# A change to a kernel

A Trainium2 kernel in Tile. Each change is traced through the code before it is run; then its result is given, and at the end why.

## The inputs

From the reference program:

~~~python
kernel_name = 'mk_perceiver_d1_seqx_r2_0d6eca'
~~~

The reference program's inputs, by name, type and shape:

~~~text
x: float32 [1, 256, 512]
ctx_1024: float32 [1, 25088, 512]
L0_xattn_Wq: float32 [512, 512]
L0_xattn_bq: float32 [512]
L0_xattn_Wk: float32 [512, 512]
L0_xattn_bk: float32 [512]
L0_xattn_Wv: float32 [512, 512]
L0_xattn_bv: float32 [512]
L0_attn_w_in: float32 [1536, 512]
L0_attn_kernel_offsets: float32 [16, 16]
L0_attn_kernel_amplitudes: float32 [16, 16]
L0_attn_kernel_sharpness: float32 [16, 16]
L0_ffn_Wg: float32 [512, 8]
L0_ffn_W1: float32 [8, 512, 1024]
L0_ffn_W2: float32 [8, 512, 1024]
L0_ffn_W3: float32 [8, 1024, 512]
~~~

## The kernel

This version passes the check below. Parts that the changes do not touch are left out, as marked.

~~~python
import math
from contextlib import ExitStack
import concourse.bass as bass
import concourse.tile as tile
from concourse import mybir
from concourse.masks import make_identity
F32 = mybir.dt.float32
FR = mybir.dt.float32r
F16 = mybir.dt.float16
BF16 = mybir.dt.bfloat16
U16 = mybir.dt.uint16
I32 = mybir.dt.int32
# ... lines 13 to 15 left out
PSUM = bass.MemoryType.PSUM
DRAM = bass.MemoryType.DRAM
D = 512
P = 128
SB = 896
# ... lines 21 to 26 stand in the diff
    mv = pool.tile([P, 2], F32, tag="ln_mv", name="ln_mv")
    if st is None:
        st = pool.tile([P, 6], F32, tag="ln_st", name="ln_st")
        nc.vector.bn_stats(st, x)
    nc.vector.bn_aggr(mv, st)
    rs = pool.tile([P, 1], F32, tag="ln_rs", name="ln_rs")
    nc.scalar.activation(rs, mv[:, 1:2], AF.Sqrt, bias=eps[:, 0:1])
    nc.vector.reciprocal(rs, rs)
    nc.vector.tensor_scalar(out, x, mv[:, 0:1], rs[:, 0:1], op0=ALU.subtract, op1=ALU.mult)
def xattn(nc, tc, a, xb, nsb, eps, idf, rd, ctp, nxt):
    KL, VL, CL, XL, ML = 4, 4, 12, 3, 2
    ctx16 = a["ctx_1024"][0].bitcast(U16).rearrange("(n two) d -> two n d", two=2)
    with ExitStack() as ctx:
        w = ctx.enter_context(tc.tile_pool(name="w", bufs=1))
        dram = ctx.enter_context(tc.tile_pool(name="qd", bufs=1, space=DRAM))
        sb = ctx.enter_context(tc.tile_pool(name="xa", bufs=2))
        ps = ctx.enter_context(tc.tile_pool(name="xa_ps", bufs=1, space=PSUM))
        qd = dram.tile([P, 8, 2, P], F32, name="qd")
        wk = w.tile([P, 2, 4, D], FR, name="wk")
        wv = w.tile([P, 2, 4, D], FR, name="wv")
        bk = w.tile([P, 4], F32, name="bk")
        bq = w.tile([P, 4], F32, name="bq")
        qs = w.tile([P, 8, 2, P], FR, name="qs")
        wraw = ctp.tile([P, 3, 4, D], F32, tag="ct", bufs=2, name="wraw")
# ... lines 51 to 54 left out
        def psum():
            return ps.tile([P, 512], F32, tag="kv", bufs=3, name="kv_ps")
        def small():
            return sb.tile([P, D], F32, tag="v", bufs=15, name="small")
        def transposed(name, emit):
            for dt in range(4):
                p = ps.tile([P, 512], F32, tag="kv", bufs=3, name="tp")
                for et in range(4):
                    nc.tensor.transpose(p[:, et * P:et * P + P],
                                        wraw[:, WI[name], et, dt * P:dt * P + P], idf)
                emit(dt, p)
        def split_to(dst):
            def emit(dt, p):
                nc.scalar.copy(dst[:, 0, dt, :], p)
# ... lines 69 to 77 left out
        def setup_q():
# ... lines 79 to 81 left out
            xh = [small() for _ in range(2)]
            for i in range(2):
                layernorm(nc, sb, xb[:, i, :], xh[i], eps)
            wq = [small() for _ in range(4)]
            transposed("L0_xattn_Wq", lambda dt, p: (nc.vector.tensor_copy if dt % 2 else nc.scalar.copy)(wq[dt], p))
            xt = [small() for _ in range(2)]
            for i in range(2):
                p = ps.tile([P, 512], F32, tag="kv", bufs=3, name="tp")
                for dt in range(4):
                    nc.tensor.transpose(p[:, dt * P:dt * P + P], xh[i][:, dt * P:dt * P + P], idf)
# ... lines 92 to 94 left out
            st = [[sb.tile([P, 2, 2, P], FR, tag="v", bufs=15, name="st") for _ in range(2)] for _ in range(2)]
            for et in range(4):
                p = ps.tile([P, 512], F32, tag="kv", bufs=3, name="q_ps")
                for dt in range(4):
                    nc.tensor.matmul(p[:, :256], lhsT=wq[dt][:, et * P:et * P + P],
                                     rhs=xt[dt // 2][:, 256 * (dt % 2):256 * (dt % 2) + 256],
                                     start=(dt == 0), stop=(dt == 3))
                qf = sb.tile([P, HALF], F32, tag="klo", bufs=2, name="qf")[:, :256]
                nc.vector.tensor_scalar(qf, p[:, :256], -0.125, bq[:, et:et + 1], op0=ALU.mult, op1=ALU.add)
                for i in range(2):
                    d = st[i][et // 2][:, et % 2]
                    f = qf[:, i * P:i * P + P]
                    nc.scalar.copy(d[:, 0, :], f)
# ... lines 108 to 119 left out
        NU = 16 * nsb
        units = [(u // (8 * nsb), (u // 8) % nsb, u % 8) for u in range(NU)]
        planes = {}
        xs = {}
        cts = {}
        tk = {}
        vt = {}
# ... lines 127 to 134 left out
        def ct_load(n):
            g, r = n // (2 * nsb), n % (2 * nsb)
            x = sb.tile([P, 8, HALF], U16, tag="x16", bufs=1, name="x16")
            nc.sync.dma_start_transpose(x, ctx16[g, r * HALF:r * HALF + HALF, :])
            xs[n] = x
        def ct_move(n):
            x = xs.pop(n)
            pl = sb.tile([P, 2, 4, HALF], U16, tag="pl16", bufs=2, name="pl16")
# ... lines 143 to 146 left out
        def ct_words(n, k):
            s, half = n // 2, n % 2
            if half == 0 and k == 0:
                cts[s] = ctp.tile([P, 2, 4, SB], FR, tag="ct", bufs=2, name="ct")
            pl = planes[n]
            c32 = sb.tile([P, HALF], F32, tag="c32", bufs=2, name="c32")
# ... lines 153 to 155 left out
            if k == 3:
                del planes[n]
            return cts[s][:, :, k, half * HALF:half * HALF + HALF], c32
        def ct_hi(c, c32):
            nc.scalar.copy(c[:, 0], c32)
        def ct_lo(c, c32):
            nc.vector.tensor_sub(c[:, 1], c32, c[:, 0].bitcast(F32))
        def k_mm(m, half):
            s, et = m // 4, m % 4
            if half == 0:
                tk[2 * m] = sb.tile([P, SB], FR, tag="tk", bufs=4, name="tk")
                tk[2 * m + 1] = sb.tile([P, SB], FR, tag="tk", bufs=4, name="tk")
            c = cts[s]
            h0 = half * HALF
            p = ps.tile([P, 512], F32, tag="kv", bufs=3, name="kps")[:, :HALF]
            n = 0
            for dt in range(4):
                for wi, ci in ((0, 0), (0, 1), (1, 0)):
                    nc.tensor.matmul(p, lhsT=wk[:, wi, dt, et * P:et * P + P],
                                     rhs=c[:, ci, dt, h0:h0 + HALF],
# ... lines 176 to 178 left out
        def k_out(m, half, p):
            et = m % 4
            h0 = half * HALF
            ta = tk[2 * m][:, h0:h0 + HALF]
            tb = tk[2 * m + 1][:, h0:h0 + HALF]
            hi = sb.tile([P, HALF], FR, tag="khi", bufs=2, name="khi")
            lo = sb.tile([P, HALF], FR, tag="klo", bufs=2, name="klo")
            nc.scalar.activation(hi, p, AF.Identity, bias=bk[:, et:et + 1])
            nc.vector.scalar_tensor_tensor(lo, p, bk[:, et:et + 1], hi.bitcast(F32),
                                           op0=ALU.add, op1=ALU.subtract)
# ... lines 189 to 191 left out
        def v_mm(gidx, k):
            s, g = gidx // 2, gidx % 2
            c = cts[s]
            p = ps.tile([P, 512], F32, tag="kv", bufs=3, name="vps")[:, :256]
# ... lines 196 to 203 left out
        def v_out(gidx, k, p):
            v = sb.tile([P, 4, 2, 64], FR, tag="v", bufs=15, name="v")
            vt[(gidx, k)] = v
            p = p.rearrange("p (h e) -> p h e", h=4)
            nc.scalar.copy(v[:, :, 0, :], p)
            nc.vector.tensor_sub(v[:, :, 1, :], p, v[:, :, 0, :].bitcast(F32))
# ... lines 210 to 216 stand in the diff
                                     rhs=t[:, half * HALF:half * HALF + HALF],
                                     start=(i == 0), stop=(i == 1))
            if (g, s) == (0, nsb - 1):
                nc.sync.dma_start(qs[:, j].bitcast(F32), qd[:, j])
            return p
        def s_max(u, p):
# ... lines 223 to 229 stand in the diff
                nc.vector.tensor_scalar(nm, mx, PSHIFT, negm[j][:, 0:1], op0=ALU.add, op1=ALU.min)
            old, negm[j] = negm.get(j), nm
            return old, nm
        def s_exp(u, p, old, nm):
            g, s, j = units[u]
            if s > 0:
                al = sb.tile([P, 1], F32, tag="al", bufs=6, name="al")
                nc.scalar.activation(al, old, AF.Exp, bias=nm[:, 0:1], scale=-1.0)
                alpha[u] = al
            pt = sb.tile([P, 2, HALF], F32, tag="p", bufs=1, name="p")
            rs = sb.tile([P, 1], F32, tag="rs", bufs=6, name="rs")
            nc.scalar.activation(pt, p, AF.Exp, bias=nm[:, 0:1], scale=-1.0, accum_out=rs)
# ... lines 242 to 252 left out
        def pt_cast(u, part):
            pq = Pt[u]
            if part == 0:
                PT[u] = sb.tile([P, NT, 2, P], FR, tag="pt", bufs=1, name="pt")
            k0, k1 = ((0, 4), (4, 7))[part]
            nc.scalar.copy(PT[u][:, k0:k1].rearrange("p t i q -> p i t q"), pq[:, :, k0:k1, :])
            if part == 1:
                del Pt[u]
        def av_mm(u):
# ... lines 262 to 270 stand in the diff
                    del vt[(gi, k)]
            return p
        def o_lo(p):
            o1 = sb.tile([P, P], F32, tag="o1", bufs=2, name="o1")
            nc.scalar.copy(o1, p[:, 128:256])
# ... lines 276 to 283 stand in the diff
            g, s, j = units[u]
            if (s, j) == (0, 0):
                accs[g] = sb.tile([P, 8, P], F32, tag="acc", bufs=1, name="acc")
                lsum[g] = sb.tile([P, 8], F32, tag="l", bufs=2, name="l")
            acc, l = accs[g], lsum[g]
            rs = rsum.pop(u)
            if s == 0:
                nc.vector.tensor_copy(acc[:, j, :], p)
                nc.gpsimd.tensor_copy(l[:, j:j + 1], rs)
            else:
                al = alpha.pop(u)
                nc.vector.scalar_tensor_tensor(acc[:, j, :], acc[:, j, :], al[:, 0:1], p,
# ... lines 296 to 316 stand in the diff
            if 0 <= u + 1 < NU:
                sp = s_mm(u + 1)
            if 0 <= u - 1 < NU:
                op = av_mm(u - 1)
            if 0 <= u + 1 < NU:
                om = s_max(u + 1, sp)
            if 0 <= u - 1 < NU:
                o1 = o_lo(op)
            if 0 <= u + 1 < NU:
                pt = s_exp(u + 1, sp, *om)
            if 0 <= u - 1 < NU:
                o_sum(op, o1)
            v = u + CL
            ct = v >= 0 and v // 4 < NH
            if ct:
                c = ct_words(v // 4, v % 4)
                ct_hi(*c)
            if 0 <= u + 1 < NU:
# ... lines 335 to 337 left out
                ct_load(n)
            if ct:
                ct_lo(*c)
            m = (u + KL) // 2
# ... lines 342 to 352 stand in the diff
            if v + ML >= 0 and (v + ML) % 4 == 0 and n < NH:
                ct_move(n)
            gidx, r = (u + VL) // 4, (u + VL) % 4
            if u + VL >= 0 and gidx < NU // 4:
                vs = [v_mm(gidx, 2 * r)]
                if vsplit[r] == 2:
                    v_out(*vs.pop())
                    vs.append(v_mm(gidx, 2 * r + 1))
# ... lines 361 to 387 stand in the diff
            if u == -2:
                setup_q()
                tisa_table(nc, a, lambda shape: sb.tile(shape, F32, tag="ti%d" % shape[-1],
                                                          bufs=3 if shape[-1] == 2 else 1, name="ti"),
                           small, psum, rd)
            slot(u)
        E = mybir.EngineType
# ... lines 395 to 400 stand in the diff
                   allow_small_or_imprecise_dtypes=True)
    off, shp, amp = (small([P, 2]) for _ in range(3))
    for src, dst in (("offsets", off), ("sharpness", shp), ("amplitudes", amp)):
        nc.gpsimd.dma_start(dst, a["L0_attn_kernel_" + src].rearrange("(t h) k -> (h k) t", t=2),
                            allow_slow_non_contiguous=True)
    own = small([P, 8])
    nc.vector.memset(own, 1.0)
    nc.gpsimd.affine_select(out=own, in_=own, pattern=[[-16, 8]], compare_op=ALU.is_ge,
                            fill=0.0, base=0, channel_multiplier=1)
    nc.gpsimd.affine_select(out=own, in_=own, pattern=[[16, 8]], compare_op=ALU.is_ge,
                            fill=0.0, base=15, channel_multiplier=-1)
    sel = small([P, 2, 16])
    nc.vector.memset(sel, 0.0)
    for t in range(2):
        nc.vector.tensor_scalar_mul(sel[:, t, 8 * t:8 * t + 8], own, amp[:, t:t + 1])
# ... lines 416 to 418 left out
    p = psum()[:16]
    for t in range(2):
        e = mid()
        nc.scalar.activation(e, rel, AF.Square, bias=off[:, t:t + 1])
        nc.scalar.activation(e, e, AF.Exp, scale=shp[:, t:t + 1])
        nc.tensor.matmul(p, lhsT=sel[:, t, :], rhs=e, start=(t == 0), stop=(t == 1))
    tab = mid()[:16]
# ... lines 426 to 455 stand in the diff
        self.xk[t], self.xq[t] = small(), small()
        p = psum()
        for dt in range(4):
            nc.tensor.matmul(p[:, dt * P:dt * P + P], lhsT=xh[:, dt * P:dt * P + P], rhs=self.rev,
                             start=True, stop=True)
        nc.vector.tensor_copy(self.xk[t], p)
        p = psum()
# ... lines 463 to 491 stand in the diff
            return ps.tile([P, 512], F32, tag=tag, bufs=bufs, name=tag)
        def small():
            return sb.tile([P, D], F32, tag="tmp", bufs=4, name="tmp")
        bias = {}
        def load_bias(i, g):
            b = bias[i, g] = sb.tile([P, 4, 2, P], F32, tag="bias", bufs=4, name="bias")
            for t in range(2):
                par, at = (1, 0) if i == t else (0, i)
                first = self.rd.offset + 4 * g * D + 256 * par + at
                nc.sync.dma_start(b[:, :, t, :], bass.AP(tensor=self.rd.tensor, offset=first,
                                                         ap=[[1, P], [D, 4], [1, P]]))
        for g in range(4):
            load_bias(0, g)
        rs = gate.sb.tile([P, 2, 16], F32, name="rs")
        scale = float(1.0 / 32.0 ** 0.5)
        def logits(i, hp):
            p = bank().rearrange("p (n j) -> p n j", n=2)
# ... lines 509 to 513 left out
        def soft(i, hp, p):
            lg = sb.tile([P, 2, 256], F32, tag="lg", bufs=4, name="lg_s")
            b = bias[i, hp // 2].rearrange("p h t q -> p h (t q)")[:, 2 * (hp % 2):2 * (hp % 2) + 2, :]
            nc.vector.scalar_tensor_tensor(lg, p, -scale, b, op0=ALU.mult, op1=ALU.subtract)
            mn = sb.tile([P, 2], F32, tag="mn", bufs=4, name="mn")
            nc.vector.tensor_reduce(mn, lg, axis=AX.X, op=ALU.min)
            for n, h in enumerate((2 * hp, 2 * hp + 1)):
                nc.scalar.activation(lg[:, n, :], lg[:, n, :], AF.Exp, bias=mn[:, n:n + 1], scale=-1.0,
                                     accum_out=rs[:, i, h:h + 1])
            return i, hp, lg
        def turn(i, hp, lg):
            pt = bank("pt", 2).rearrange("p (n t q) -> p n t q", n=2, t=2)
            for n in range(2):
                for t in range(2):
                    nc.tensor.transpose(pt[:, n, t, :], lg[:, n, t * P:t * P + P], self.idf)
            pts = sb.tile([P, 2, 2, P], F32, tag="pts", bufs=3, name="pts")
            nc.scalar.copy(pts, pt)
            return i, hp, pts
        def out(i, hp, pts):
            half = hp // 4
            if hp % 4 == 0:
                o[i, half] = bank("o", 2)
# ... lines 536 to 539 left out
        def fin(i, half, t):
            s = slice(256 * half, 256 * half + 256)
            t = t[:, :256].rearrange("p (h d) -> p h d", h=8)
            nc.vector.tensor_mul(t, o[i, half][:, :256].rearrange("p (h d) -> p h d", h=8),
                                 rs[:, i, 8 * half:8 * half + 8].rearrange("p (h u) -> p h u", u=1)
                                 .to_broadcast([P, 8, 32]))
            nc.vector.tensor_add(self.xb[:, i, s], self.xb[:, i, s], t.rearrange("p h d -> p (h d)"))
            gate.stats(i, half)
        o = {}
# ... lines 549 to 567 stand in the diff
                pa.append(soft(*new))
            if n >= 3:
                i, hp, _ = pb[0]
                out(*pb.pop(0))
                if hp % 4 == 3:
                    half = slice(2 * hp - 6, 2 * hp + 2)
                    nc.vector.reciprocal(rs[:, i, half], rs[:, i, half])
                    if (i, hp) != (1, 7):
                        fin(i, hp // 4, small())
                    if (i, hp) == (0, 7):
                        gate.norm(0)
                if i == 1 and hp == 1:
                    gate.logits(0, bank)
                if i == 1 and hp == 3:
                    gate.choose(0)
        self.warm(AF.Sqrt)
        return lambda t: fin(1, 1, t)
class Gate:
    def __init__(self, nc, a, xb, eps, idf, sb):
        self.nc, self.xb, self.eps, self.idf, self.sb = nc, xb, eps, idf, sb
        self.ones = sb.tile([P, P], BF16, name="ones")
        nc.vector.memset(self.ones, 1.0)
        self.before = sb.tile([P, P], BF16, name="before")
        nc.gpsimd.affine_select(out=self.before, in_=self.ones, pattern=[[1, P]], compare_op=ALU.is_gt,
                                fill=0.0, base=0, channel_multiplier=-1)
        self.slot = sb.tile([P, 256], F32, name="slot")
        nc.gpsimd.iota(self.slot, pattern=[[1, 256]], base=1, channel_multiplier=0,
                       allow_small_or_imprecise_dtypes=True)
        self.ex = sb.tile([P, 8], F32, name="ex")
        nc.gpsimd.iota(self.ex, pattern=[[1, 8]], base=0, channel_multiplier=0, allow_small_or_imprecise_dtypes=True)
        self.lower = sb.tile([P, 8, 8], F32, name="lower")
        nc.vector.memset(self.lower, 1.0)
        nc.gpsimd.affine_select(out=self.lower, in_=self.lower,
                                pattern=[[1, 8], [-1, 8]], compare_op=ALU.is_gt,
                                fill=0.0, base=0, channel_multiplier=0)
        self.wg = sb.tile([P, 4, 8], F32, name="wg")
        nc.sync.dma_start(self.wg, a["L0_ffn_Wg"].rearrange("(t p) e -> p t e", p=P))
        self.xh = sb.tile([P, 2, D], F32, name="xh")
        self.xr = sb.tile([P, 2, 2, D], FR, name="xr")
        self.st = {}
        self.lg = sb.tile([P, 2, 8], F32, name="lg")
        self.rank = sb.tile([P, 2, 8], F32, name="rank")
        self.sel = sb.tile([P, 2, 8], BF16, name="sel")
        self.pos = sb.tile([P, 2, 8], F32, name="pos")
        self.oh = [sb.tile([P, 12, P], FR, name=f"oh{i}") for i in range(2)]
    def stats(self, i, half):
        if half == 0:
            self.st[i] = self.sb.tile([P, 2, 6], F32, tag="ln_st2", bufs=2, name="ln_st2")
        self.nc.vector.bn_stats(self.st[i][:, half, :], self.xb[:, i, 256 * half:256 * half + 256])
    def norm(self, i):
        layernorm(self.nc, self.sb, self.xb[:, i, :], self.xh[:, i, :], self.eps, self.st[i])
    def logits(self, i, bank):
        nc = self.nc
        p = bank()
        for dt in range(4):
            nc.tensor.transpose(p[:, dt * P:dt * P + P], self.xh[:, i, dt * P:dt * P + P], self.idf)
        xt = self.sb.tile([P, D], F32, tag="xt", bufs=1, name="xt")
        nc.vector.tensor_copy(xt, p)
        nc.scalar.copy(self.xr[:, 0, i], self.xh[:, i, :])
        nc.gpsimd.tensor_sub(self.xr[:, 1, i], self.xh[:, i, :], self.xr[:, 0, i].bitcast(F32))
        p = bank()
# ... lines 629 to 632 left out
    def choose(self, i):
# ... lines 634 to 636 left out
        own = lg[:, i, :].rearrange("p (e o) -> p e o", o=1).to_broadcast([P, 8, 8])
        oth = lg[:, i, :].rearrange("p (o e) -> p o e", o=1).to_broadcast([P, 8, 8])
        nc.vector.tensor_tensor(gt, oth, own, op=ALU.is_gt)
        nc.vector.tensor_tensor(ge, oth, own, op=ALU.is_ge)
# ... lines 641 to 644 left out
    def number(self, bank):
        nc, sel, sb = self.nc, self.sel, self.sb
        cp = bank()
        nc.tensor.matmul(cp[:, 0:8], lhsT=self.before, rhs=sel[:, 0, :], start=True, stop=True)
        nc.tensor.matmul(cp[:, 8:16], lhsT=self.ones, rhs=sel[:, 0, :], start=True, stop=False)
        nc.tensor.matmul(cp[:, 8:16], lhsT=self.before, rhs=sel[:, 1, :], start=False, stop=True)
        nc.vector.scalar_tensor_tensor(self.pos, cp[:, 0:16].rearrange("p (i e) -> p i e", i=2), 1.0, sel,
                                       op0=ALU.add, op1=ALU.mult)
        cn = bank()
        nc.tensor.matmul(cn[:, 0:8], lhsT=self.ones, rhs=sel[:, 0, :], start=True, stop=False)
        nc.tensor.matmul(cn[:, 0:8], lhsT=self.ones, rhs=sel[:, 1, :], start=False, stop=True)
        for e in range(2):
            self.one_hots(e)
        self.over = sb.tile([P, 8], F32, name="over")
        nc.vector.tensor_single_scalar(self.over, cn[:, 0:8], P + 0.5, op=ALU.is_gt)
    def one_hots(self, t):
        for i in range(2):
            col, at = (self.pos[:, i, t:t + 1], 0) if t < 8 else (self.pos3[:, i, t - 8:t - 7], P)
            self.nc.vector.tensor_scalar(self.oh[i][:, t, :], self.slot[:, at:at + P], col, None, op0=ALU.is_equal)
    def weights(self):
        nc, sb = self.nc, self.sb
# ... lines 666 to 676 left out
    def combine(self):
        nc, s01, w2 = self.nc, self.s01, self.w2
        nc.vector.tensor_scalar_add(w2[:, 0], w2[:, 1], 1.0)
        nc.vector.reciprocal(w2[:, 0], w2[:, 0])
# ... lines 681 to 683 left out
        for i in range(2):
            nc.vector.tensor_scalar_mul(c1, s01[:, 0, i], w2[:, 0, i:i + 1])
            nc.vector.scalar_tensor_tensor(self.comb[:, i, 0:8], s01[:, 1, i], w2[:, 1, i:i + 1], c1,
                                           op0=ALU.mult, op1=ALU.add)
    def places(self):
        nc, sb, over, comb = self.nc, self.sb, self.over, self.comb
# ... lines 690 to 694 left out
        for k in range(3):
            nc.vector.scalar_tensor_tensor(mask[:, k, :], nth, float(k), over, op0=ALU.is_equal, op1=ALU.mult)
        num = sb.tile([P, 4], F32, name="num")
        t3 = sb.tile([P, 3, 8], F32, name="t3")
        nc.vector.tensor_mul(t3, mask, self.ex.rearrange("p (o e) -> p o e", o=1).to_broadcast([P, 3, 8]))
# ... lines 700 to 709 left out
def moe(nc, tc, xb, idf, gate, loaded, at, fin, ps0, done):
    with ExitStack() as ctx:
        sb = ctx.enter_context(tc.tile_pool(name="mo", bufs=1, reuse_waits="tile"))
# ... lines 713 to 716 left out
        fin(sb.tile([P, D], F32, tag="sl", bufs=2, name="tmp"))
        gate.norm(1)
        loaded.split(2, nc.gpsimd)
        gate.logits(1, bank0)
        at.warm(AF.Exp)
        loaded.split(3, nc.gpsimd)
        gate.choose(1)
        gate.number(bank0)
        gate.weights()
        at.warm(AF.Silu)
        done()
        ps = ctx.enter_context(tc.tile_pool(name="mo_ps", bufs=1, space=PSUM, reuse_waits="tile"))
        xr, oh = gate.xr, gate.oh
# ... lines 730 to 738 stand in the diff
                        nc.tensor.matmul(p, lhsT=xr[:, k, i, dt * P:dt * P + P], rhs=oh[i][:, 2 * g:2 * g + 2, :],
                                         start=(i + k == 0), stop=(i + k == 2))
                nc.scalar.copy(xg[g][:, 0, dt, :], p)
                nc.vector.tensor_sub(xg[g][:, 1, dt, :], p, xg[g][:, 0, dt, :].bitcast(F32))
        back = sb.tile([P, 12, 2, P], FR, name="back")
        def turn_back(g):
            p = bank("t", 2).rearrange("p (t i q) -> p t i q", t=2, i=2)
            for k in range(2):
                for i in range(2):
                    nc.tensor.transpose(p[:, k, i, :], oh[i][:, 2 * g + k, :].bitcast(F32), idf)
            nc.scalar.copy(back[:, 2 * g:2 * g + 2], p)
        def places():
            gate.places()
            loaded.numbers = gate.numbers
        def three(p, x, w, first, last):
            for n, (xi, wi) in enumerate(((0, 0), (0, 1), (1, 0))):
                nc.tensor.matmul(p, lhsT=x[xi], rhs=w[wi], start=(first and n == 0), stop=(last and n == 2))
        class Tile:
# ... lines 757 to 763 stand in the diff
                for dt in range(4):
                    three(p, [xg[g][:, k, dt, s:s + P] for k in range(2)], (wh[:, dt, :], wl[:, dt, :]),
                          dt == 0, dt == 3)
                if w == 0:
                    sl = sb.tile([P, D], F32, tag="sl", bufs=2, name="sl")
                    nc.scalar.activation(sl, p, AF.Silu)
# ... lines 770 to 775 stand in the diff
                    nc.tensor.transpose(p[:, k * P:k * P + P], self.u[hh][:, k * P:k * P + P], idf)
                ut = sb.tile([P, 2, D], FR, tag="ut", bufs=2, name="ut")
                nc.scalar.copy(ut[:, 0], p)
                nc.vector.tensor_sub(ut[:, 1], p, ut[:, 0].bitcast(F32))
                self.u[hh] = ut
            def second(self, hh):
                wh, wl = loaded.take(self.t, 2, hh)
                if hh == 0:
                    self.y = bank("y", 1)
                for k in range(4):
                    three(self.y, [self.u[hh][:, n, k * P:k * P + P] for n in range(2)], (wh[:, k, :], wl[:, k, :]),
                          hh + k == 0, hh + k == 4)
                if hh == 1:
                    yr = sb.tile([P, 2, D], FR, tag="yr", bufs=2, name="yr")
                    nc.scalar.copy(yr[:, 0], self.y)
                    nc.vector.tensor_sub(yr[:, 1], self.y, yr[:, 0].bitcast(F32))
                    self.y = yr
            def spread(self):
                for i in range(2):
                    p = bank(f"o{i}", 1)
                    for n in range(2):
                        nc.tensor.matmul(p, lhsT=back[:, self.t, i, :], rhs=self.y[:, n],
                                         start=(n == 0), stop=(n == 1))
                    nc.vector.scalar_tensor_tensor(xb[:, i, :], p, gate.comb[:, i, self.t:self.t + 1], xb[:, i, :],
                                                   op0=ALU.mult, op1=ALU.add)
        def tiles(ts, extra):
# ... lines 802 to 843 stand in the diff
        self.nc, self.a, self.pool = nc, a, pool
        self.order = []
        for ts in (range(9), range(9, 11)):
            for t in ts:
                self.order += [(t, 0, 0), (t, 1, 0)] + [(t - 1, 2, 1)] * (t != ts[0])
                self.order += [(t, 0, 1), (t, 1, 1), (t, 2, 0)]
            self.order.append((ts[-1], 2, 1))
        self.raw, self.parts, self.expert = {}, {}, {}
        self.nload = self.nsplit = 0
    def load(self, n):
        while self.nload < min(n, len(self.order)):
            t, w, hh = key = self.order[self.nload]
            if t < 8:
                e = slice(t, t + 1)
# ... lines 858 to 862 left out
            if w < 2:
                src = self.a["L0_ffn_W%d" % (w + 1)][e, :, hh * D:hh * D + D].rearrange("o (t p) h -> p (o t) h", p=P)
            else:
                src = self.a["L0_ffn_W3"][e, hh * D:hh * D + D, :].rearrange("o (t p) d -> p (o t) d", p=P)
            self.raw[key] = self.pool.tile([P, 4, D], F32, tag="raw", bufs=RAWS, name="raw")
            self.nc.sync.dma_start(self.raw[key], src)
            self.nload += 1
    def split(self, n, engine=None):
        while self.nsplit < min(n, len(self.order)):
            self.load(self.nsplit + 1)
            key = self.order[self.nsplit]
            raw = self.raw.pop(key)
            part = self.out.tile([P, 2, 4, D], FR, tag="part", bufs=PARTS, name="part")
            self.nc.scalar.copy(part[:, 0], raw)
            engine = engine or (self.nc.gpsimd if self.nsplit % 3 == 2 else self.nc.vector)
            engine.tensor_sub(part[:, 1], raw, part[:, 0].bitcast(F32))
            self.parts[key] = part[:, 0], part[:, 1]
            self.nsplit += 1
    def take(self, *key):
        n = self.order.index(key)
        end = 54 if n < 54 else len(self.order)
        self.load(min(n + PARTS + RAWS, end))
        self.split(min(n + PARTS, end))
        return self.parts.pop(key)
def body(nc, tc, a, out, nsb=14, upto=3):
    with ExitStack() as ctx:
        cp = ctx.enter_context(tc.tile_pool(name="const", bufs=1))
        dr = ctx.enter_context(tc.tile_pool(name="drt", bufs=1, space=DRAM))
        idf = cp.tile([P, P], F32, name="idf")
        make_identity(nc, idf)
        eps = cp.tile([P, 1], F32, name="eps")
        nc.vector.memset(eps, 1e-5)
        xb = cp.tile([P, 2, D], F32, name="xb")
        nc.sync.dma_start(xb, a["x"].rearrange("o (p two) d -> p (o two) d", two=2))
        rd = dr.tile([16, 2, 256], F32, name="rd")
        rev = cp.tile([P, P], F32, name="rev")
        nc.vector.memset(rev, 1.0)
        nc.gpsimd.affine_select(out=rev, in_=rev, pattern=[[1, P]], compare_op=ALU.is_equal,
                                fill=0.0, base=-(P - 1), channel_multiplier=1)
        own = cp.tile([P, 4], F32, name="own")
        nc.vector.memset(own, 1.0)
        nc.gpsimd.affine_select(out=own, in_=own, pattern=[[-32, 4]], compare_op=ALU.is_ge,
                                fill=0.0, base=0, channel_multiplier=1)
        nc.gpsimd.affine_select(out=own, in_=own, pattern=[[32, 4]], compare_op=ALU.is_ge,
                                fill=0.0, base=31, channel_multiplier=-1)
        E = mybir.EngineType
        junk = cp.tile([P, 1], F32, name="junk")
# ... lines 910 to 916 stand in the diff
            gp = c2.enter_context(tc.tile_pool(name="gate", bufs=1, reuse_waits="tile"))
            gate = Gate(nc, a, xb, eps, idf, gp)
            sb = c3.enter_context(tc.tile_pool(name="at", bufs=1, reuse_waits="tile"))
            c4 = ExitStack()
            ps = c4.enter_context(tc.tile_pool(name="at_ps", bufs=1, space=PSUM, reuse_waits="tile"))
            w.load(RAWS)
            with tc.manual_schedule(engines={E.PE, E.Activation, E.DVE, E.Pool}):
                fin = at.run(tc, sb, ps, gate)
                c3.close()
                moe(nc, tc, xb, idf, gate, w, at, fin, ps, c4.close)
        nc.sync.dma_start(out.rearrange("o (p two) d -> p (o two) d", two=2), xb)
# ... lines 928 to 945 left out
~~~

## The check

Each version is built for the chip and then run in the instruction-level simulator with its race detector on. The run must end, and the outputs must be finite and agree with the reference within bounds. A version can fail by a data race, a semaphore race, a deadlock, NaN or inf, wrong values, a read of memory that it has not written, or a refusal by the build. The simulator fills memory that was never written with NaN and refuses most reads of bytes that still belong to an earlier tile. Tile gives a tile its slot at its first write; tiles of one tag take their slots in the order in which the code first writes them, while other ready work may be reordered; a deadlock over slots is found when the kernel is built. The race detector takes semaphore waits and drains, with what follows from them, as order. Queue order serves between TensorE's matmuls and transposes, except in the row-tile case below; on another engine it does not order a compute instruction's write after an earlier compute instruction's read, whatever the distance. It also counts as data races, when nothing orders them, two engines on one PSUM bank and 32-partition quadrant, reads included; two matmuls from different row tiles of one tiling mode into one bank and quadrant; and two Pool instructions in which different Q7 cores both read or both write the same 16 partitions, the cores being counted from each operand's start partition. A wait on an engine's compute instruction covers its earlier compute instructions. Most reads of SBUF or PSUM bytes last written under another tensor's name are refused, padding included.

## Change 1, to the kernel above

~~~diff
--- before.py
+++ after.py
@@ -21,6 +21,7 @@
 HALF = 448
 NT = 7
 PSHIFT = 15 * math.log(2.0)
+FILL = 1, 1
 RAWS = 7
 PARTS = 4
 def layernorm(nc, pool, x, out, eps, st=None):
@@ -210,7 +211,7 @@
         def s_mm(u):
             g, s, j = units[u]
             t = tk.pop(u)
-            p = ps.tile([P, 2, 512], F32, tag="s", bufs=1, name="s_ps")[:, :, :HALF]
+            p = ps.tile([P, 2, 512], F32, tag="s", bufs=2, name="s_ps")[:, :, :HALF]
             for half in range(2):
                 for i in range(2):
                     nc.tensor.matmul(p[:, half, :], lhsT=qs[:, j, i, :],
@@ -223,7 +224,7 @@
             g, s, j = units[u]
             mx = sb.tile([P, 1], F32, tag="mx", bufs=3, name="mx")
             nc.vector.tensor_reduce(mx, p, axis=AX.XY, op=ALU.min)
-            nm = sb.tile([P, 1], F32, tag="nm", bufs=20, name="nm")
+            nm = sb.tile([P, 1], F32, tag="nm", bufs=10, name="nm")
             if s == 0:
                 nc.vector.tensor_scalar_add(nm, mx, PSHIFT)
             else:
@@ -262,9 +263,9 @@
             g, s, j = units[u]
             t = PT.pop(u)
             gi = u // 4
-            p = ps.tile([P, 512], F32, tag="o", bufs=1, name="av_ps")[:, :256]
+            p = ps.tile([P, 512], F32, tag="o", bufs=1, name="av_ps")
             for k in range(NT):
-                nc.tensor.matmul(p, lhsT=vt[(gi, k)][:, j % 4, :, :], rhs=t[:, k, :, :],
+                nc.tensor.matmul(p[:, :256], lhsT=vt[(gi, k)][:, j % 4, :, :], rhs=t[:, k, :, :],
                                  start=(k == 0), stop=(k == NT - 1))
             if j % 4 == 3:
                 for k in range(NT):
@@ -276,8 +277,8 @@
             return o1
         def o_sum(p, o1):
             nc.vector.tensor_add(o1, p[:, 0:128], o1)
-        def ot_mm(o1):
-            p = ps.tile([P, 512], F32, tag="ot", bufs=1, name="ot_ps")[:, :P]
+        def ot_mm(p, o1):
+            p = p[:, 384:512]
             nc.tensor.transpose(p, o1, idf)
             return p
         def acc_out(u, p):
@@ -296,21 +297,20 @@
                                                op0=ALU.mult, op1=ALU.add)
                 nc.gpsimd.tensor_scalar(l[:, j:j + 1], l[:, j:j + 1], al[:, 0:1], rs[:, 0:1],
                                         op0=ALU.mult, op1=ALU.add)
-            if s == nsb - 1 and j == 7:
-                rl = sb.tile([P, 8], F32, tag="rl", bufs=1, name="rl")
-                nc.vector.reciprocal(rl, l)
-                o = acc[:, :, 0:64]
-                nc.vector.tensor_add(o, o, acc[:, :, 64:128])
-                for h in range(8):
-                    xs = xb[:, g, h * 64:h * 64 + 64]
-                    nc.vector.scalar_tensor_tensor(xs, acc[:, h, 0:64], rl[:, h:h + 1], xs,
-                                                   op0=ALU.mult, op1=ALU.add)
+            if s == nsb - 1:
+                o = acc[:, j, 0:64]
+                x = xb[:, g, j * 64:j * 64 + 64]
+                nc.vector.tensor_add(o, o, acc[:, j, 64:128])
+                nc.vector.reciprocal(l[:, j:j + 1], l[:, j:j + 1])
+                nc.vector.scalar_tensor_tensor(x, o, l[:, j:j + 1], x, op0=ALU.mult, op1=ALU.add)
+                nxt.stats(g, j)
         NH = 4 * nsb
         vsplit = (2, 2, 2, 1)
         setup_k()
         vpend = None
         def slot(u):
             nonlocal vpend
+            prepare(u)
             if vpend is not None:
                 v_out(*vpend)
                 vpend = None
@@ -342,11 +342,13 @@
             k = u + KL >= 0 and m < NU // 2
             if k:
                 kp = k_mm(m, (u + KL) % 2)
+            fill(u, FILL[0])
             if 0 <= u - 1 < NU:
-                tp = ot_mm(o1)
+                tp = ot_mm(op, o1)
                 acc_out(u - 1, tp)
             if k:
                 k_out(*kp)
+            fill(u, FILL[1])
             if 0 <= u < NU:
                 pt_cast(u, 0)
             n = (v + ML) // 4
@@ -361,27 +363,24 @@
                 vpend = vs.pop()
             if 0 <= u < NU:
                 pt_cast(u, 1)
-            ahead(u)
-        def ahead(u):
+            if u == NU - 1:
+                nxt.warm(AF.Sqrt)
+        ahead = []
+        def prepare(u):
             at = nxt
             if u == NU - 12:
                 at.load_w(ctp)
             if u == NU - 10:
                 at.norm(0, sb, small())
-            if u == NU - 6:
-                at.turn(0, small, psum)
-            if u >= NU - 4 and u < NU - 1:
-                if u == NU - 4:
-                    at.wt = ctp.tile([P, 3, 4, D], F32, tag="ct", bufs=2, name="w_in_t")
-                at.turn_w((0, 1, 2)[u - NU + 4], psum)
-            if u == NU - 1:
+            if u == NU - 4:
                 at.take(ctp)
-                at.keys(0, psum)
-                at.values(0, psum)
-            if u == NU:
-                at.queries(0, psum)
-            if u == NU - 2:
-                at.warm(AF.Sqrt)
+                ahead.extend(at.turn_w(0, psum) + [lambda: at.turn(0, small, psum)] + at.keys(0, psum) +
+                             at.turn_w(1, psum) + at.values(0, psum) + at.turn_w(2, psum) + at.queries(0, psum))
+        def fill(u, n):
+            if u >= NU - 4:
+                for f in ahead[:n]:
+                    f()
+                del ahead[:n]
         for u in range(-CL - XL, -1):
             if u == -VL - 1:
                 setup_v()
@@ -395,6 +394,7 @@
         with tc.manual_schedule(engines={E.PE, E.Activation, E.DVE}):
             for u in range(-1, NU + 2):
                 slot(u)
+            fill(NU, len(ahead))
 def tisa_table(nc, a, small, mid, psum, rd):
     rel = mid()
     nc.gpsimd.iota(rel, pattern=[[1, D]], base=-255, channel_multiplier=0,
@@ -426,30 +426,43 @@
     nc.vector.tensor_copy(tab.rearrange("h (w m) -> h m w", w=2), p.rearrange("h (m w) -> h m w", w=2))
     nc.gpsimd.dma_start(rd.rearrange("h w m -> h (w m)"), tab)
 class Attn:
-    def __init__(self, nc, a, xb, eps, idf, rev, own, junk, rd):
+    def __init__(self, nc, a, xb, eps, idf, rev, own, junk, rd, stp):
         self.nc, self.a, self.xb, self.eps, self.idf, self.rev, self.own, self.rd = nc, a, xb, eps, idf, rev, own, rd
         self.xh, self.xq, self.xk = {}, {}, {}
         self.junk = junk
+        self.st = {}
+        self.stp = stp
     def load_w(self, pool):
-        self.raw = pool.tile([P, 3, 4, D], F32, tag="ct", bufs=2, name="w_in")
+        room = pool.tile([P, 14, D], F32, tag="ct", bufs=2, name="w_in")
+        self.raw = room[:, 0:12].rearrange("p (c t) d -> p c t d", c=3)
+        self.q = room[:, 0:8].rearrange("p (t r) d -> p t r d", t=2)
+        self.k = room[:, 12:14].rearrange("p a (c q) -> p (a c) q", q=256)
         for c in range(3):
             self.nc.sync.dma_start(self.raw[:, c],
                                    self.a["L0_attn_w_in"][c * D:c * D + D].rearrange("(t p) d -> p t d", p=P))
+    def take(self, pool):
+        room = pool.tile([P, 14, D], F32, tag="ct", bufs=2, name="w_in_t")
+        self.wt = room[:, 0:12].rearrange("p (c t) d -> p c t d", c=3)
+        self.v = room[:, 12:14]
     def turn_w(self, c, psum):
-        for dt in range(4):
-            p = psum()
-            for et in range(4):
-                self.nc.tensor.transpose(p[:, et * P:et * P + P], self.raw[:, c, et, dt * P:dt * P + P], self.idf)
-            (self.nc.vector.tensor_copy if dt % 2 else self.nc.scalar.copy)(self.wt[:, c, dt, :], p)
-    def take(self, pool):
-        kqv = pool.tile([P, 12, D], F32, tag="ct", bufs=2, name="kqv")
-        self.k = kqv[:, 0:2].rearrange("p a (c q) -> p (a c) q", q=256)
-        self.v = kqv[:, 2:4]
-        self.q = kqv[:, 4:12].rearrange("p (t r) d -> p t r d", t=2)
+        def piece(k):
+            def f():
+                for dt in (2 * k, 2 * k + 1):
+                    p = psum()
+                    for et in range(4):
+                        self.nc.tensor.transpose(p[:, et * P:et * P + P], self.raw[:, c, et, dt * P:dt * P + P],
+                                                 self.idf)
+                    (self.nc.vector.tensor_copy if dt % 2 else self.nc.scalar.copy)(self.wt[:, c, dt, :], p)
+            return f
+        return [piece(k) for k in range(2)]
     def warm(self, function):
         self.nc.scalar.activation(self.junk, self.eps, function)
+    def stats(self, t, j):
+        if j == 0:
+            self.st[t] = self.stp.tile([P, 8, 6], F32, tag="st8", bufs=2, name="st8")
+        self.nc.vector.bn_stats(self.st[t][:, j, :], self.xb[:, t, 64 * j:64 * j + 64])
     def norm(self, t, pool, xh):
-        layernorm(self.nc, pool, self.xb[:, t, :], xh, self.eps)
+        layernorm(self.nc, pool, self.xb[:, t, :], xh, self.eps, self.st[t])
         self.xh[t] = xh
     def turn(self, t, small, psum):
         nc, xh = self.nc, self.xh[t]
@@ -463,29 +476,45 @@
         for dt in range(4):
             nc.tensor.transpose(p[:, dt * P:dt * P + P], xh[:, dt * P:dt * P + P], self.idf)
         nc.scalar.copy(self.xq[t], p)
-    def project(self, w, x, psum):
-        p = psum()
-        for c in range(4):
-            for dt in range(4):
-                self.nc.tensor.matmul(p[:, c * P:c * P + P], lhsT=self.wt[:, w, dt, c * P:c * P + P],
-                                      rhs=x[:, dt * P:dt * P + P], start=(dt == 0), stop=(dt == 3))
-        return p.rearrange("p (c q) -> p c q", c=4)
+    def project(self, w, x, psum, done):
+        bank = []
+        def piece(c):
+            def f():
+                if c % 2 == 0:
+                    bank.append(psum())
+                p = bank[-1]
+                for dt in range(4):
+                    self.nc.tensor.matmul(p[:, c % 2 * P:c % 2 * P + P], lhsT=self.wt[:, w, dt, c * P:c * P + P],
+                                          rhs=x()[:, dt * P:dt * P + P], start=(dt == 0), stop=(dt == 3))
+                if c % 2:
+                    done(slice(c - 1, c + 1), p[:, :256].rearrange("p (c q) -> p c q", c=2))
+            return f
+        return [piece(c) for c in range(4)]
     def keys(self, t, psum):
-        self.nc.scalar.copy(self.k[:, :, t * P:t * P + P], self.project(0, self.xk[t], psum))
+        def done(c, p):
+            self.nc.scalar.copy(self.k[:, c, t * P:t * P + P], p)
+        return self.project(0, lambda: self.xk[t], psum, done)
     def queries(self, t, psum):
-        p = self.project(2, self.xq[t], psum)
-        for r in range(4):
-            out = self.q[:, t, r].rearrange("p (c q) -> p c q", c=4)
-            if r % 2:
-                self.nc.vector.tensor_scalar_mul(out, p, self.own[:, r:r + 1])
-            else:
-                self.nc.scalar.activation(out, p, AF.Copy, scale=self.own[:, r:r + 1])
+        def done(c, p):
+            for r in range(4):
+                out = self.q[:, t, r].rearrange("p (c q) -> p c q", c=4)[:, c, :]
+                if r % 2:
+                    self.nc.vector.tensor_scalar_mul(out, p, self.own[:, r:r + 1])
+                else:
+                    self.nc.scalar.activation(out, p, AF.Copy, scale=self.own[:, r:r + 1])
+        return self.project(2, lambda: self.xq[t], psum, done)
     def values(self, t, psum):
-        p = psum()
-        for dt in range(4):
-            self.nc.tensor.matmul(p, lhsT=self.xk[t][:, dt * P:dt * P + P], rhs=self.wt[:, 1, dt, :],
-                                  start=(dt == 0), stop=(dt == 3))
-        self.nc.vector.tensor_copy(self.v[:, t, :], p)
+        bank = []
+        def piece(dt):
+            def f():
+                if dt == 0:
+                    bank.append(psum())
+                self.nc.tensor.matmul(bank[0], lhsT=self.xk[t][:, dt * P:dt * P + P], rhs=self.wt[:, 1, dt, :],
+                                      start=(dt == 0), stop=(dt == 3))
+                if dt == 3:
+                    self.nc.vector.tensor_copy(self.v[:, t, :], bank[0])
+            return f
+        return [piece(dt) for dt in range(4)]
     def run(self, tc, sb, ps, gate):
         nc, k, q, v = self.nc, self.k, self.q, self.v
         def bank(tag="x", bufs=4):
@@ -549,19 +578,21 @@
         self.norm(1, sb, small())
         self.warm(AF.Exp)
         self.turn(1, small, bank)
-        self.keys(1, bank)
+        todo = self.keys(1, bank)
         pa, pb = [], []
         order = [(i, hp) for i in range(2) for hp in range(8)]
+        for f in todo:
+            f()
+        todo = self.values(1, bank) + self.queries(1, bank)
         for n in range(len(order) + 3):
             if n < len(order):
                 i, hp = order[n]
                 new = logits(i, hp)
                 if hp % 2 == 1 and i == 0:
                     load_bias(1, hp // 2)
-            if n == 1:
-                self.values(1, bank)
-            if n == 4:
-                self.queries(1, bank)
+            for f in todo[:2]:
+                f()
+            del todo[:2]
             if n >= 2 and pa:
                 pb.append(turn(*pa.pop(0)))
             if n < len(order):
@@ -730,9 +761,10 @@
         def bank(tag, bufs):
             return ps.tile([P, 512], F32, tag=tag, bufs=bufs, name=tag)
         xg = {}
-        def gather(g):
-            xg[g] = sb.tile([P, 2, 4, 2 * P], FR, tag="xg", bufs=2, name="xg")
-            for dt in range(4):
+        def gather(g, dts=range(4)):
+            for dt in dts:
+                if dt == 0:
+                    xg[g] = sb.tile([P, 2, 4, 2 * P], FR, tag="xg", bufs=2, name="xg")
                 p = bank("h", 3)[:, :2 * P]
                 for i in range(2):
                     for k in range(2):
@@ -757,7 +789,7 @@
             def __init__(self, t):
                 self.t = t
                 self.u = [None, None]
-            def hidden(self, hh, w):
+            def hidden(self, hh, w, then=None):
                 g, s = self.t // 2, self.t % 2 * P
                 wh, wl = loaded.take(self.t, w, hh)
                 p = bank("h", 3)
@@ -770,6 +802,8 @@
                     self.u[hh] = sl
                 else:
                     nc.vector.tensor_mul(self.u[hh], p, self.u[hh])
+                if then:
+                    then()
             def turn(self, hh):
                 p = bank("t", 2)
                 for k in range(4):
@@ -802,42 +836,46 @@
             old = None
             for t in ts + [None]:
                 new = None if t is None else Tile(t)
+                ex = extra.get(t, [None] * 4)
                 if new:
-                    new.hidden(0, 0)
+                    new.hidden(0, 0, ex[0])
                 if old:
                     old.turn(1)
                 if new:
-                    new.hidden(0, 1)
-                if t in extra:
-                    extra[t]()
+                    new.hidden(0, 1, ex[1])
                 if old:
                     old.second(1)
                 if new:
-                    new.hidden(1, 0)
+                    new.hidden(1, 0, ex[2])
                     new.turn(0)
-                    new.hidden(1, 1)
+                    new.hidden(1, 1, ex[3])
                 if old:
                     old.spread()
                 if new:
                     new.second(0)
                 old = new
+        def one_hots(g):
+            for t in (2 * g, 2 * g + 1):
+                if t < 11:
+                    gate.one_hots(t)
+                else:
+                    for i in range(2):
+                        nc.vector.tensor_copy(oh[i][:, t, :], oh[i][:, t - 1, :].bitcast(F32))
         def pair(g):
-            def f():
-                for t in (2 * g, 2 * g + 1):
-                    if t < 11:
-                        gate.one_hots(t)
-                    else:
-                        for i in range(2):
-                            nc.vector.tensor_copy(oh[i][:, t, :], oh[i][:, t - 1, :].bitcast(F32))
-                gather(g)
-                turn_back(g)
-            return f
+            return [lambda dt=dt: gather(g, [dt]) for dt in range(3)] + [lambda: (gather(g, [3]), turn_back(g))]
+        extra = {2 * g - 1: pair(g) for g in range(1, 5)}
+        extra[0] = [None, lambda: turn_back(0), None, lambda: one_hots(1)]
+        extra[2] = [None, None, places, lambda: one_hots(2)]
+        extra[4] = [None, None, None, lambda: one_hots(3)]
+        extra[6] = [None, None, None, lambda: one_hots(4)]
         gather(0)
         gate.combine()
-        tiles(list(range(9)), {0: lambda: turn_back(0), 1: pair(1), 2: places, 3: pair(2), 5: pair(3), 7: pair(4)})
+        tiles(list(range(9)), extra)
         n = nc.values_load(gate.numbers[0:1, 3:4], min_val=0, max_val=3)
         with tc.If(n > 1):
-            pair(5)()
+            one_hots(5)
+            for f in pair(5):
+                f()
             tiles([9, 10], {})
 class Weights:
     def __init__(self, nc, a, pool):
@@ -910,7 +948,7 @@
         with ExitStack() as c2:
             c3 = ExitStack()
             ctp = c3.enter_context(tc.tile_pool(name="ctp", bufs=1, side="right"))
-            at = Attn(nc, a, xb, eps, idf, rev, own, junk, rd)
+            at = Attn(nc, a, xb, eps, idf, rev, own, junk, rd, cp)
             xattn(nc, tc, a, xb, nsb, eps, idf, rd, ctp, at)
             wpool = c2.enter_context(tc.tile_pool(name="moew", bufs=1, reuse_waits="tile"))
             w = Weights(nc, a, wpool)
~~~

### Trace

1. Hunks, in order.
 - `FILL = 1, 1` is added.
 - Tag "s" in PSUM goes from `bufs=1` to `bufs=2`; tag "nm" goes from 20 to 10.
 - `av_mm` keeps the whole bank, and `ot_mm` transposes into `p[:, 384:512]` of that bank; tag "ot" goes.
 - `acc_out` finishes each head at once, takes the reciprocal in `l` itself and calls `nxt.stats`; "rl" goes.
 - `prepare(u)` runs at slot start, `fill` twice per slot, and a final `fill(NU, len(ahead))` is added.
 - `Attn` gets `stp` (the const pool), two 14-row "ct" tiles in place of three, and projections cut into closures.
 - `run` drains `todo` two per trip.
 - `moe` cuts `gather` by `dt`, separates `one_hots`, and runs callbacks inside `hidden`.

2. PSUM in xattn. "s" is [P,2,512] F32, 4 KiB, two banks a slot. Before: kv 3 + s 2 + o 1 + ot 1 = 7. After: 3 + 4 + 1 = 8, which equals the eight banks per partition that the Trainium skill's PSUM page gives. The visible helpers all take tag "kv", so the sum fits exactly.

3. Does the transpose damage the AV sum in the same bank? `o_lo` reads columns 128:256, `o_sum` reads 0:128 and writes `o1`, and the transpose takes `o1` as input, so it follows both reads. A starting write clears bits, not data, and no matmul accumulates there afterwards. `acc_out` reads `tp`; the next `av_mm` needs the one "o" slot and so follows that read. ACT and DVE reads of the bank are chained through `o1`. Closed.

4. Do ten "nm" slots suffice? Tile u is read by `s_exp(u)`, then by `s_max(u+8)` and `s_exp(u+8)`. At `s_max(u+8)` eight older tiles plus the new one are live: nine. Tile u+10 is first written after u's last reader. At the second group, `s == 0`, `old` is not read. Closed.

5. The head finish. For `s == nsb - 1`, `acc[:, j]` and `l[:, j:j+1]` receive their last update just above, from DVE and Pool, and the reciprocal touches the same tile, so a wait follows from the dependency. Pool's next write is to another column. `x` covers columns 64j to 64j+63, and eight heads cover 512. `rl` has no remaining reader.

6. Statistics. `self.st[t]` is first written at j = 0 and has all eight records after j = 7. For t = 0 that is `acc_out(111)` in slot 112 with nsb = 14; `norm(0)` runs at NU-10 = 214. For t = 1 it is `acc_out(223)` in slot 224; `norm(1)` is in `run`, later. `bn_aggr` gets [P,8,6], as Gate passes [P,2,6], and equal counts of 64 make the aggregate that of the row. The two st8 tiles hold 192 bytes each per partition; the xattn pools shrink by "rl" and ten "nm" tiles.

7. "ct" slots. The weight room is 14·512·4 = 28672 bytes; a context tile is 2·4·896·4 = 28672, so the slot size stays. Context tile 26 is last read by `k_mm` and `v_mm` in slot 211 (u+4 = 215). Tile 27 is first written in slot 204 and last read in slot 219. `load_w` in slot 212 takes tile 26's slot. `take` in slot 220 precedes the first write of `w_in_t`, which follows tile 27's last reader. No third tile is requested, so both rooms live on into `run`.

8. Overlaps inside `w_in`: raw rows 0:12, `q` rows 0:8, `k` rows 12:14. `q[:, 0]` lies over raw c = 0, and `q[:, 1]` over c = 1. The list order is turn_w(0) two pieces, turn, keys four, turn_w(1) two, values four, turn_w(2) two, queries four: 19. Both raw planes have been turned before queries write, and c = 2 in rows 8:12 is untouched. `v` in `w_in_t` rows 12:14 misses `wt` in 0:12. Names match, as these are views of one tile each.

9. Running the fill by hand. Slots 220 to 225 call two fills each, twelve pieces; `fill(NU, 7)` runs the last seven, with the pool still open. At 220 both pieces are turn_w(0); at 221 come `turn` and keys piece 0. `lambda: self.xk[t]` is evaluated when called, after `turn`. keys needs `wt[:, 0]`, values `wt[:, 1]`, queries `wt[:, 2]`: each is written earlier in the list.

10. Can a bank held between pieces starve "kv"? From slot 220, `m < NU // 2` is false (224//2 = 112) and `gidx` is 56, not below 56, so only the fills ask for kv apart from the pending v_out at the start of slot 220. One bank is held at a time by a projection. Two column groups in one bank run one after the other: c = 0 is complete before c = 1 starts and clears bits. `done` reads columns 0:256, all written.

11. Tag "v", 15 slots, with `norm(0)` now earlier in slot 214. Live: seven for gidx 53, seven at most for gidx 54, and `xh`: 15. `av_mm(215)` in slot 216 drops the seven of gidx 53 before `v_mm` begins gidx 55. `av_mm(219)` early in slot 220 drops gidx 54 before `turn` wants `xk` and `xq` in 221. No cycle.

12. `run`. keys(1) completes before the loop. `todo` has eight pieces: values in n = 0 and 1, queries in n = 2 and 3. The first `out` is at n = 3 and logits of i = 1 start at n = 8, both after their producers. Bank "x" has four slots; a held projection bank plus the logits tiles awaiting `soft` stays below that.

13. moe. `gather(g, [0])` creates `xg[g]` at tile 2g-1. `xg[2]` at t = 3 reuses the slot of `xg[0]`, whose last reader is tile 1. one_hots(1) at t = 0 precedes pair(1) at t = 1; one_hots(2), (3), (4) at t = 2, 4, 6 precede pairs at 3, 5, 7. one_hots(4) reads `pos3` for t = 8 and 9, after `places` at t = 2. `loaded.numbers` is needed only from list index 47, reached when n + 11 exceeds 47, well after t = 2. `turn_back(0)` in t = 0 precedes spread of tile 0 in trip 1. In the `If`, one_hots(5) writes slice 10, then copies it to 11, before pair(5).

14. Forecast. The riskiest new access is the transpose into the live AV bank, closed by `nc.tensor.transpose(p, o1, idf)` depending on `o1`, which both bank readers feed. Next comes `q` over `raw`, closed by the order of `ahead`. What remains uncertain is the full PSUM count with some lines left out. A pass is expected.

Verdict before the run: it passes the check (chance of passing: 86 in 100).

### Result

The version passed the check.

## Why change 1 passed

A near version deadlocked:

~~~text
DeadlockException: Deadlock detected!
Tile kqv_21033 (needed by I-21194, InstTensorCopy from kernel.py::494) is waiting for a slot of tag 'ct' of pool 'ctp' (bufs=2); all of that tag's slots are held by w_in_20320, w_in_t_21032.
If the tiles on a line above must be live at the same time, raise bufs= for their tag or give some of them another tag.
  line 979, in kernel: with tile.TileContext(nc) as tc:
~~~

From that version to this one:

~~~diff
--- before.py
+++ after.py
@@ -434,8 +434,15 @@
         self.stp = stp
     def load_w(self, pool):
-        self.raw = pool.tile([P, 3, 4, D], F32, tag="ct", bufs=2, name="w_in")
+        room = pool.tile([P, 14, D], F32, tag="ct", bufs=2, name="w_in")
+        self.raw = room[:, 0:12].rearrange("p (c t) d -> p c t d", c=3)
+        self.q = room[:, 0:8].rearrange("p (t r) d -> p t r d", t=2)
+        self.k = room[:, 12:14].rearrange("p a (c q) -> p (a c) q", q=256)
         for c in range(3):
             self.nc.sync.dma_start(self.raw[:, c],
                                    self.a["L0_attn_w_in"][c * D:c * D + D].rearrange("(t p) d -> p t d", p=P))
+    def take(self, pool):
+        room = pool.tile([P, 14, D], F32, tag="ct", bufs=2, name="w_in_t")
+        self.wt = room[:, 0:12].rearrange("p (c t) d -> p c t d", c=3)
+        self.v = room[:, 12:14]
     def turn_w(self, c, psum):
         def piece(k):
@@ -449,10 +456,4 @@
             return f
         return [piece(k) for k in range(2)]
-    def take(self, pool):
-        self.wt = pool.tile([P, 3, 4, D], F32, tag="ct", bufs=2, name="w_in_t")
-        kqv = pool.tile([P, 12, D], F32, tag="ct", bufs=2, name="kqv")
-        self.k = kqv[:, 0:2].rearrange("p a (c q) -> p (a c) q", q=256)
-        self.v = kqv[:, 2:4]
-        self.q = kqv[:, 4:12].rearrange("p (t r) d -> p t r d", t=2)
     def warm(self, function):
         self.nc.scalar.activation(self.junk, self.eps, function)
~~~

Attention's weights and the projections of its first half of rows are prepared inside cross-attention, where tag 'ct' has `bufs=2`. The easiest break is one tile too many. `ahead` interleaves: `turn_w(0)`, `turn`, `keys`, `turn_w(1)`, `values`, `turn_w(2)`, `queries`. `w_in` is therefore still to be read by `turn_w(1)` and `turn_w(2)` when `keys` makes its first output, and `w_in_t` stays live for the projections.

The near version put `k`, `v` and `q` into a third 'ct' tile, `kqv`. Its message names the result: `kqv_21033` waits while `w_in_20320` and `w_in_t_21032` hold both slots. Counted through the hunk headers, line 494 of that version is the `self.nc.scalar.copy(self.k[:, c, ...], p)` of `keys`. Later turns of `w_in` stand behind it in the order of the code, which `tc.manual_schedule` keeps here on PE, Activation and DVE, so the slot cannot be released.

Here `room = pool.tile([P, 14, D], ...)` makes each weight tile hold outputs too. `k` has rows 12:14 of `w_in` and `v` rows 12:14 of `w_in_t`, clear of the weights. `q` takes rows 0:8, over weight planes 0 and 1; `queries` comes last in `ahead`, after every `turn_w`. Fourteen rows are 14·512·4 = 28672 bytes, the size of a context tile. The rule, that a tile needs a free slot of its tag at its first write, comes from the check's text and the message.

On a chip. No chip run of this version is shown, and a pass in the simulator leaves that open.

The trace in hindsight. Steps 7 and 8 decide it: two rooms, no third request, and raw planes turned before `q` covers them. Step 14 ranks the transpose into the AV bank above this, but names the overlap next.

Step 10 is false in "only the fills ask for kv apart from the pending v_out": `v_out` asks only for tag "v"; its PSUM bank was taken by `v_mm(55, 6)` in slot 219.

Recounted and right: 8 PSUM banks, 19 pieces as 12 + 7, 15 "v" slots, index 47. The bank total and the use of `numbers` rest partly on left-out lines; the pass settles that the PSUM fits and that the slots do not deadlock.

To carry over. When work is cut into interleaved pieces, list which tiles of each tag are still to be read at each first write, and compare with `bufs`; where an output is laid over an input, check that every read of the input comes earlier in the order.
